# A change to a kernel

A Trainium2 kernel in raw Bass. Each change is traced through the code before it is run; then its result is given, and at the end why.

## The inputs

The reference program's inputs, by name, type and shape:

~~~text
x: float32 [8, 256, 256]
ctx_2048: float32 [8, 77, 512]
mask_BxS2_ik0: int32 [8, 77]
g_xattn: float32 [2]
g_ffn: float32 [2]
L0_xattn_b: float32 [1]
L0_ffn_gate_w: float32 [64, 256]
L0_ffn_gate_bias: float32 [64]
L0_ffn_Wg: float32 [64, 176, 256]
L0_ffn_Wu: float32 [64, 176, 256]
L0_ffn_Wd: float32 [64, 256, 176]
L0_ffn_Sg: float32 [352, 256]
L0_ffn_Su: float32 [352, 256]
L0_ffn_Sd: float32 [256, 352]
L1_xattn_w_qkv: float32 [768, 256]
L1_xattn_w_proj: float32 [256, 256]
L1_xattn_b_proj: float32 [256]
L1_ffn_norm_w: float32 [256]
L1_ffn_w1: float32 [1024, 256]
L1_ffn_w3: float32 [1024, 256]
L1_ffn_w2: float32 [256, 1024]
L1_ffn_gate_w: float32 [8, 256]
L1_ffn_a1: float32 [8, 16, 256]
L1_ffn_b1: float32 [8, 1024, 16]
L1_ffn_a3: float32 [8, 16, 256]
L1_ffn_b3: float32 [8, 1024, 16]
L1_ffn_a2: float32 [8, 16, 1024]
L1_ffn_b2: float32 [8, 256, 16]
~~~

## The kernel

This version passes the check below. Parts that the changes do not touch are left out, as marked.

~~~python
from contextlib import ExitStack
import concourse.bass as bass
from concourse import mybir
F32 = mybir.dt.float32
F32R = mybir.dt.float32r
BF16 = mybir.dt.bfloat16
FP16 = mybir.dt.float16
I32 = mybir.dt.int32
ALU = mybir.AluOpType
ACT = mybir.ActivationFunctionType
AX = mybir.AxisListType.X
P = 128
BATCH, SEQ, D = 8, 256, 256
T = BATCH * SEQ
NT = T // P
TB = SEQ // P
DC = D // P
# ... lines 18 to 26 left out
HPV = 4
GROUPS = H1 // HPV
# ... lines 29 to 32 left out
NG1 = H1 // HG1
# ... lines 34 to 60 left out
AHEAD = 3
# ... lines 62 to 65 left out
class Chain:
    def __init__(self, eng, sem):
        self.eng, self.sem, self.base, self.k = eng, sem, 0, 0
    def at(self, base):
# ... lines 70 to 78 left out
def after(eng, sem, count):
    if not (isinstance(count, int) and count <= 0):
        eng.wait_ge(sem, count)
def bass_flamingo(nc, A, out):
    with ExitStack() as ctx:
# ... lines 84 to 102 left out
        ident = sb("ident", [P, P])
        triE = sb("triE", [P, E1, E1])
        gates = sb("gates", [P, 4])
        tg = sb("tg", [P, 4])
        nS = sb("nS", [P, 2, D])
# ... lines 108 to 166 left out
        with ExitStack() as region:
# ... lines 168 to 177 left out
            wproj = s("wproj", [P, NG1, D])
# ... lines 179 to 182 left out
            rec = s("rec", [P, TB, HPV])
            recX = s("recX", [P, TB, HPV, P // HPV])
# ... lines 185 to 188 left out
            attN = s("attN", [P, NG1, SEQ])
# ... lines 190 to 268 left out
        ps = ctx.enter_context(nc.psum_tensor("ps", [P, 8, 512], F32))
# ... lines 270 to 272 left out
        dve_own, dve_sub, dve_norms, dve_turn, pool_own, pool_turn = (sem(n) for n in ("dve_own", "dve_sub", "dve_norms", "dve_turn", "pool_own", "pool_turn"))
# ... lines 274 to 306 left out
        d_s, d_mx, d_hl, d_nm, d_nd, d_pt, d_exp, d_pv, d_au, d_den, d_rx, d_att, d_pr, d_x = (
            sem(n) for n in ("d_s", "d_mx", "d_hl", "d_nm", "d_nd", "d_pt", "d_exp", "d_pv", "d_au", "d_den", "d_rx", "d_att", "d_pr", "d_x"))
        e_in, e_st, e_sel = (sem(n) for n in ("e_in", "e_st", "e_sel"))
# ... lines 310 to 322 left out
        def col(ap, t):
            return ap[:, bass.ds(t, 1)]
# ... lines 325 to 347 left out
        def table(eng, row, first, n, low, high):
            _, values = nc.values_load_multi_w_load_instructions(
                row[0:1, bass.ds(first, n)], engines=[eng.engine], min_val=low, max_val=high,
                skip_runtime_bounds_check_because="the tables are clamped to these bounds when they are made")
            return values
        EARLY_B, LATE_B = slice(0, NT - 4), slice(NT - 4, NT)
        EARLY_E, LATE_E = slice(0, NT - 2 * TB), slice(NT - 2 * TB, NT)
        def inside(j):
            return not isinstance(j, int) or 0 <= j < NRUN
        def stores_of(q):
            return (NRUN - q + YS - 1) // YS
        STEPS = TB * H1
# ... lines 360 to 366 stand in the diff
            n = len(FIRST_BANKS) if isinstance(b, int) and b == 0 else 1
            return FIRST_BANKS[j % n], j - n
        def unit_needs(j):
            return -1 if j < U_K else ROWS_OF[j][0] + U_K if j in ROWS_OF else 0
# ... lines 371 to 379 stand in the diff
        def group(b, gi):
            return GROUPS * b + gi
        def first_of(n):
            return 2 * n - 1
        def second_of(n):
            return 2 * n
# ... lines 386 to 389 left out
        def den_bank(b, gi):
            return HEAD_BANK if last_batch(b) and gi > 1 else (TB * HPV * gi + DEN_AT + AHEAD) % SCORE_BANKS
        def att_read(b, gi):
            return ATT_STEPS * (NG1 * b + gi // 2) + 1 + gi % 2
        def away_done(b, gi):
            return ATT_STEPS * (NG1 * b + gi // 2) + (ATT_STEPS if gi % 2 else 1)
# ... lines 396 to 414 stand in the diff
            b, k = (b - 1, k + STEPS) if k < 0 else (b + 1, k - STEPS) if k >= STEPS else (b, k)
            return None if isinstance(b, int) and not 0 <= b < BATCH else (b, k)
        def group_at(b, k, steps):
            n = at_step(b, k - steps)
            return (n[0], n[1] // (TB * HPV)) if n and n[1] % (TB * HPV) == 0 else None
        def units_at(b, k, later=0):
            for j, steps in enumerate(UNIT_AT):
                if steps[-1] < STEPS and k - later in steps and to_come(b + 1):
                    yield b + 1, j, steps.index(k - later), len(steps)
                if steps[-1] >= STEPS and k - later + STEPS in steps and not (isinstance(b, int) and (b == 0 or k >= STEPS)):
                    yield b, j, steps.index(k - later + STEPS), len(steps)
        def to_come(b):
            return not isinstance(b, int) or b < BATCH
        def last_batch(b):
            return isinstance(b, int) and b + 1 == BATCH
# ... lines 430 to 449 left out
        def _(sp):
# ... lines 451 to 484 left out
            for q in range(WSLOT - 1):
                sp.wait_ge(w_ld[q], 32)
                sp.sem_inc(w_ready, 1)
            sp.wait_ge(b_er, 1)
            with sp.Fori(1, E0 // WSLOT) as i:
                for q in range(WSLOT):
# ... lines 491 to 495 left out
                    sp.sem_inc(w_ready, 1)
            sp.wait_ge(w_ld[WSLOT - 1], 32 * E0 // WSLOT)
            sp.sem_inc(w_ready, 1)
# ... lines 499 to 501 left out
            for kind in range(2):
                for q in range(HPV):
                    rows, h = (2 * q + kind) * DH1, HPV * kind + q
                    sp.dma_start(wproj[rows:rows + DH1], A["wproj"][h * DH1:(h + 1) * DH1]).then_inc(ld_d, 16)
# ... lines 506 to 524 left out
            def load_values(b):
                if b >= 2:
                    sp.wait_ge(d_pv, H1 * (b - 1))
                for g in range(NG1):
                    for kind in range(2):
                        sp.dma_start(v1[0:NKEY, b % 2, 0, g, kind, :, kind, :], A["ctx"][b][:, D:2 * D].rearrange("k (g e q d) -> g e k q d", g=NG1, e=2, q=HPV)[g, kind]).then_inc(d_cv[b % 2], 16)
            def store_nT(b):
                sp.wait_ge(e_in, e_copied(b, TB - 1))
# ... lines 533 to 583 left out
        def _(pool):
# ... lines 585 to 638 left out
            def gather(b):
                need = pool.value_load(exp_row[0:1, b:b + 1], min_val=1, max_val=E0)
                pool.wait_ge(w_ready, need)
                pool.sem_inc(pool_turn, 1)
# ... lines 643 to 645 left out
                pool.indirect_dma_start(out=xg[:, b % XS, :], out_offset=None, in_=n1_rows,
                                        in_offset=bass.IndirectOffsetOnAxis(ap=idx[:, b:b + 1], axis=0)).then_inc(c_g[b % XS], 16)
# ... lines 648 to 665 left out
            def gather_row(b, s, r, k):
                u = TOPK * (TB * b + r) + k
                q = TB * s + r
                pool.indirect_dma_start(out=yg[:, q, k, :], out_offset=None, in_=y_rows,
                                        in_offset=bass.IndirectOffsetOnAxis(ap=slotG[:, u:u + 1], axis=0)).then_inc(k_half if (b, r) == (0, 1) and k < HALF_ROWS else k_ld[q], 16)
# ... lines 671 to 676 left out
            def gather_in_turn(b, n, step):
# ... lines 678 to 680 left out
                pool.wait_ge(d_mx, step + AHEAD)
                pool.sem_inc(pool_turn, 1)
# ... lines 683 to 687 left out
            own.at(own.k)
# ... lines 689 to 694 left out
            def split(k):
# ... lines 696 to 706 left out
                def part(ap, j):
                    return ap[:, j:j + 1, :] if 6 <= k < 10 else ap[:, j * RAW // 2:(j + 1) * RAW // 2]
                own.step(pool.tensor_tensor(part(low, 0), part(raw, 0), part(high, 0).bitcast(F32), ALU.subtract))
                pool.tensor_tensor(part(low, 1), part(raw, 1), part(high, 1).bitcast(F32), ALU.subtract).then_inc(r_done, 1)
            def e_power(b):
                pool.wait_ge(e_in, E_STEPS * b + E_VE)
                tiles = slice(TB * b, TB * (b + 1))
                pool.tensor_tensor(r0[:, tiles], ve[:, tiles], half[:, tiles], ALU.pow).then_inc(e_in, 1)
            def context(b, r):
                pool.wait_ge(d_ctx, 16 * b + 16)
                if not (isinstance(b, int) and b < 2):
                    pool.wait_ge(d_pt, EXPS * (b - 1))
                    pool.sem_inc(pool_turn, 1)
                rows = kM[0:DKEY, r, :, 0:NKEY]
                pool.tensor_copy(rows, kraw[0:DKEY]).then_inc(d_ck, 1)
                pool.wait_ge(d_ck, CK * b + 1)
                pool.tensor_tensor(ktmp[0:DKEY], rows.bitcast(F32), klow[0:DKEY].unsqueeze(2).broadcast_to([DKEY, HP1, NKEY]), ALU.mult).then_inc(d_ck, 1)
                pool.wait_ge(d_ck, CK * b + 2)
                pool.tensor_tensor(rows, kraw[0:DKEY], ktmp[0:DKEY], ALU.subtract).then_inc(d_ck, 1)
            def add_bias(b):
                pool.wait_ge(d_n, TB * b + TB)
# ... lines 728 to 738 stand in the diff
            def sum_rows(b, r):
                t, q = TB * b + r, TB * (b % 2) + r
                pool.wait_ge(k_ld[q], landed(b, r))
                pool.wait_ge(k_red, 2 * t)
                own.step(pool.tensor_tensor(yg[:, q, 0:2, :], yg[:, q, 0:2, :], yg[:, q, 4:6, :], ALU.add))
                own.link(pool.tensor_tensor(yg[:, q, 2:4, :], yg[:, q, 2:4, :], yg[:, q, 6:8, :], ALU.add))
# ... lines 745 to 747 left out
            def long_work(b, quarter):
# ... lines 749 to 753 left out
                if last_batch(b) and quarter == 1:
                    f_rest_nT(0)
                if last_batch(b) and quarter == 2:
                    f_masks(0)
                if last_batch(b) and quarter == 3:
                    f_rest_lT(0)
            def pool_batch(b, s, i):
# ... lines 761 to 771 left out
                for n in range(TB * TOPK):
                    at = GATHER_STEP * n
                    if to_come(b + 3):
                        gather_in_turn(b + 3, n, STEPS * b + at)
                    if at in SUM_AFTER and b and to_come(b + 2):
                        sum_rows(b + 2, SUM_AFTER.index(at))
                    if at == (FIRST_VE_AT if b == 0 else VE_AT) and to_come(b + 2):
                        power_d(b + 7, slice(s, s + 1))
                    if at == E_POW_AT and b:
# ... lines 781 to 788 stand in the diff
                    own.link(pool.memset(triE[:], 1.0))
                    pool.affine_select(out=triE[:], in_=triE[:], compare_op=ALU.is_gt, fill=0.0, base=0,
                                       pattern=[[1, E1], [-1, E1]], channel_multiplier=0).then_inc(const_ready, 1)
            def f_masks(b):
                pool.wait_ge(e_sel, SEL_DONE + SEL_STEPS * (TB * b >= EARLY_E.stop))
                after(pool, f_low, LOW_STEPS * b)
                tiles = slice(TB * b, TB * (b + 1))
                for kind in range(3):
                    pool.tensor_copy(maskS[:, kind, :, :].rearrange("p t (e r) -> p t e r", e=E1),
                                     selE[:, kind, tiles, :].unsqueeze(3).broadcast_to([P, TB, E1, R1]))
                pool.tensor_copy(maskS[:, 3, :, :], rho[:, tiles].unsqueeze(2).broadcast_to([P, TB, ER])).then_inc(f_low, 1)
# ... lines 800 to 814 left out
            pool.wait_ge(d_zero, ZERO_PIECES)
            context(0, 0)
            for n in range(NORM_GATHERS, TB * TOPK):
                gather_row(1, 1, *divmod(n, TOPK))
            pool.wait_ge(d_gate, 1)
            add_bias(0)
# ... lines 821 to 828 stand in the diff
                f_masks(b)
                f_rest_lT(b)
        @block.scalar
        def _(act):
            act.wait_ge(ld_small, 64)
            act.activation(tg[:], gates[:], ACT.Tanh).then_inc(tanh_ready, 1)
            def a_copy_nT(t, r):
                act.wait_ge(a_t, t + 1)
                after(act, a_s, t - 1)
                act.copy(nT[:, r, :, :], ps[:, 0, 0:D].rearrange("p (c n) -> p c n", c=DC)).then_inc(a_nT, 1)
# ... lines 839 to 842 left out
            def a_copy_pT(t):
                act.wait_ge(a_pt, t + 1)
                after(act, a_o, t)
                for c in range(DC):
                    act.copy(pTA[:, c * HC0:(c + 1) * HC0, :],
# ... lines 848 to 860 left out
            def b_copy_nT(t):
                r = t % 2
                act.wait_ge(b_t, t + 1)
                act.copy(turned(t), ps[:, 3 * r, 0:D].rearrange("p (c n) -> p c n", c=DC)).then_inc(b_nT, 1)
# ... lines 865 to 870 left out
            def s_y_out(t, r, i):
                act.wait_ge(c_dn, t + 1)
                after(act, s_add, t - 1)
                act.activation(yC[:, r, :], ps[:, 6, 0:D], ACT.Copy, scale=tg[:, 2:3]).then_inc(s_y, 1)
            def s_copy_hT(t):
                act.wait_ge(s_th, t + 1)
                after(act, c_dn, t)
                act.copy(hT[:], ps[0:IC, 4, :].rearrange("p (f c n) -> p f c n", f=2, c=2)).then_inc(s_hT, 1)
# ... lines 879 to 882 left out
            def s_step(t, r, i, tiles=()):
                first = isinstance(t, int) and t == 0
                for f in range(2):
# ... lines 886 to 888 left out
                    act.copy(us[:, f, :], ps[:, 2 + f, I0:GU]).then_inc(s_u, 1)
# ... lines 890 to 911 left out
            def c_copy_xT(b, n):
# ... lines 913 to 916 left out
                act.copy(xT[:, n % 2, :, :], ps[:, n % 2, 0:D].rearrange("p (c n) -> p c n", c=DC)).then_inc(c_xT, 1)
            def store_y(b, n):
                act.wait_ge(c_y, b + 1)
                act.dma_start(y_rows[bass.ds(b * P, P), :], yC[:, n % YS, :]).then_inc(c_st[n % YS], 16)
# ... lines 921 to 943 left out
            def l_copy_hT(n):
# ... lines 945 to 948 left out
                act.copy(hT[:], ps[0:IC, 5, :].rearrange("p (f c n) -> p f c n", f=2, c=2)).then_inc(l_hT, 1)
# ... lines 950 to 961 left out
            def d_unit(b, r, j):
# ... lines 963 to 965 left out
                if j < U_K:
                    i = act.copy(nTD[:], two)
                elif j == U_K:
                    i = act.copy(kqh[:, 0, :, :], two)
                elif j == U_V:
                    for kind in range(2):
                        i = act.copy(v1[:, r, 1:3, :, kind, :, kind, :].rearrange("p t g q d -> p (t g) q d"),
                                     ps[:, bank, :].rearrange("p (t e q d) -> p t e q d", t=TB * NG1, e=2, q=HPV)[:, :, kind, :, :])
                elif j == U_Q:
                    i = act.activation(kqh[:, 1, :, :], two, ACT.Copy, scale=float(DH1) ** -0.5)
                else:
                    m, p = ROWS_OF[j]
                    if m:
                        for h in range(2):
                            rows = slice(h * (P // 2), (P // 2, DKEY)[h])
                            i = act.copy(qP[rows, p:p + 2, h, :], ps[rows, bank, :].rearrange("p (c n) -> p c n", c=DC))
                    else:
                        i = act.copy(kM[0:DKEY, r, p:p + 2, NKEY:NK1], ps[0:DKEY, bank, :].rearrange("p (c n) -> p c n", c=DC))
                i.then_inc(d_ea, 1)
            def d_land(b, gi):
                act.wait_ge(d_nm, first_of(group(b, gi) + 1))
                after(act, d_nd, 16 * XROWS * group(b, gi))
                act.copy(nmT[:], ps[0:XROWS * HPV, 4, SEQ:2 * SEQ]).then_inc(d_nm, 1)
            def d_move(b, gi):
                act.wait_ge(d_nm, second_of(group(b, gi) + 1))
                for m in range(XROWS):
                    act.dma_start(qP[DKEY + m:DKEY + m + 1, 2 * gi:2 * gi + 2, :, :].rearrange("p a e n -> p (a e) n").bitcast(F32), nmT[m * HPV:(m + 1) * HPV, :]).then_inc(d_nd, 16)
            def d_exps(b, gi, i):
# ... lines 994 to 999 stand in the diff
                act.copy(attU[:], ps[:, 4, 0:SEQ]).then_inc(d_au, 1)
            def f_high_nT(b, r, i):
                act.wait_ge(f_ld[r], 16 * (i + 1))
                after(act, f_h, FC1 * (b - 1))
                act.copy(nTE[0][:, r, :, :], nA[:, r, :, :]).then_inc(f_nT, 1)
            def f_copy_masks(b, r):
                act.wait_ge(f_low, LOW_STEPS * b + LOW_TURNED)
                after(act, f_out, OUT_STEPS * (b - 1))
                act.copy(maskT[:, r, 0:2, :], ps[:, 6, :].rearrange("p (k n) -> p k n", k=2))
                act.copy(maskT[:, r, 2:4, :], ps[:, 7, :].rearrange("p (k n) -> p k n", k=2)).then_inc(f_low, 1)
            def f_high_lT(b, r):
                act.wait_ge(f_low, LOW_STEPS * b + LOW_CHOSEN)
                after(act, f_d, FC1 * (b - 1))
                act.copy(lT[0][:, r, :, :, :], lF).then_inc(f_low, 1)
            def f_copy_half():
                act.wait_ge(f_half, 1)
                act.wait_ge(d_ck, CK * BATCH)
                act.copy(maskT[:, 0, 0:2, :], ps[:, HEAD_BANK, :].rearrange("p (k n) -> p k n", k=2)).then_inc(f_half, 1)
            def f_copy_rest():
                act.wait_ge(f_low, LOW_TURNED)
                act.copy(maskT[:, 0, 2:4, :], ps[:, HEAD_BANK, :].rearrange("p (k n) -> p k n", k=2)).then_inc(f_low, 1)
# ... lines 1021 to 1023 left out
            def f_head(k):
                if k == SELECT_AT[0]:
                    e_exp(EARLY_E, 0)
                if k == HEAD_HIGH_AT:
# ... lines 1028 to 1030 left out
                if k == HEAD_HALF_AT + 1:
                    f_copy_half()
                if k == HEAD_TURN_AT + 1:
                    f_copy_rest()
                if k == HEAD_COPY_AT:
                    act.wait_ge(d_pt, EXPS * (BATCH - 1))
                    f_high_lT(0, 0)
            def d_step(b, r, k):
                if n := group_at(b, k, MOVE_AT):
                    d_move(*n)
                if n := group_at(b, k, LAND_AT):
                    d_land(*n)
                for i, at in enumerate(BANK_AT):
                    if n := group_at(b, k, at):
# ... lines 1045 to 1050 stand in the diff
                    if part == parts - 1:
                        d_unit(u, r if u is b else 1 - r, j)
            def d_batch(b, r, i):
                for k in range(STEPS):
                    d_step(b, r, k)
            for j in range(UNITS):
                d_unit(0, 0, j)
            batches(act, d_batch)
            for k in range(STEPS, STEPS + TAIL):
# ... lines 1060 to 1065 left out
            def f_high_g(b, f):
# ... lines 1067 to 1070 left out
                act.copy(gT[0][:, f % 2, :, :], gg[:, f % 2, :, :]).then_inc(f_gh, 1)
                act.wait_ge(f_gs, n + 1)
                act.copy(gsT[0][:, f % 2, :], gsum[:, f % 2, :]).then_inc(f_gsh, 1)
            def f_batch(b, r, i):
                for f in range(FC1):
                    if f == LATE_EXP_AT and isinstance(b, int) and b == 0:
                        e_exp(LATE_E, 1)
                    if f == PREP_AT + 1 and not last_batch(b):
                        f_copy_masks(b + 1, 1 - r)
                    f_silu(b, f, False)
                    if f == LOW_AT + 1 and not last_batch(b):
# ... lines 1082 to 1085 left out
                    if f == OUT_AT and not last_batch(b):
# ... lines 1087 to 1091 left out
        def _(pe):
            def mm(o, lhsT, rhs, start, stop, **kw):
                return pe.matmul(o, lhsT, rhs, start=start, stop=stop, **kw)
            def transpose_n(bank, r):
                for c in range(DC):
                    last = pe.transpose(ps[:, bank, c * P:(c + 1) * P], nS[:, r, c * P:(c + 1) * P], ident[:])
                return last
            pe.wait_ge(const_ready, 2)
            two_idents = ident[:].unsqueeze(1).broadcast_to([P, 2, P])
            def keep_busy(bank, n):
                for _ in range(n):
                    mm(ps[:, bank, 0:2 * P], ident[:], two_idents, True, True)
# ... lines 1104 to 1341 left out
            def d_unit(b, j, parts=(0, 1)):
                bank, last_unit = unit_bank(b, j)
                after(pe, d_ea, UNITS * b + last_unit + 1)
                if last_unit in RESTS:
                    pe.wait_ge(d_el, len(RESTS) * b + RESTS.index(last_unit) + 1)
# ... lines 1347 to 1353 left out
                elif j in (U_K, U_Q):
                    at = D if j == U_K else 0
                    for g in parts:
                        for c in range(DC):
                            last = mm(ps[:, bank, g * SEQ:(g + 1) * SEQ], wqkv[:, c, at + g * P:at + (g + 1) * P], nTD[:, c, :], c == 0, c == DC - 1)
                elif j == U_V:
                    for r in parts:
                        for c in range(DC):
                            last = mm(ps[:, bank, r * D:(r + 1) * D], nTD[:, c, r * P:(r + 1) * P], wqkv[:, c, 2 * D:3 * D], c == 0, c == DC - 1)
                else:
                    m, p0 = ROWS_OF[j]
# ... lines 1365 to 1367 left out
                    for e in range(2):
                        p = p0 + e
                        o = ps[:, bank, e * SEQ:(e + 1) * SEQ]
                        mm(o, place[:, 2 - 2 * m, p % NPAR, :], kqh[:, m, p // NPAR, :], True, False)
                        last = mm(o, place[:, 3 - 2 * m, p % NPAR, :], kql[:, m, p // NPAR, :], False, True)
                if 1 in parts:
                    last.then_inc(d_p, 1)
            def d_scores(b, k, s):
                h, t = k // TB, k % TB
                if k % (TB * HPV) == 0:
# ... lines 1378 to 1380 left out
                after(pe, d_mx, STEPS * b + k - SCORE_BANKS + 1)
                mm(ps[:, k % SCORE_BANKS, 0:NKP], qP[0:DKEY, h // 2, h % 2, t * P:(t + 1) * P], kM[0:DKEY, s, h // 2, :], True, True).then_inc(d_s, 1)
            KEYS_AT = (0, NKEY, NKEY + P)
            def d_turn_max(b, gi):
                pe.wait_ge(d_hl, 2 * group(b, gi) + 2)
                after(pe, d_nm, second_of(group(b, gi)))
                after(pe, d_au, group(b, gi) - 1)
                for t in range(TB):
                    last = pe.transpose(ps[0:XROWS * HPV, 4, SEQ + t * P:SEQ + (t + 1) * P], hl[:, gi % 2, t, :, :].rearrange("p x q -> p (x q)").bitcast(F32), ident[:])
                last.then_inc(d_nm, 1)
            def d_across(b, gi, i, s):
                if i == 0:
                    pe.wait_ge(d_nd, 16 * XROWS * (group(b, gi) + 1))
                after(pe, d_exp, EXPS * b + BANKS * gi + i - 2)
                for half in range(2):
                    h, c = HPV * gi + (2 * i + half) // 3, (2 * i + half) % 3
                    last = mm(ps[:, 5 + i % 3, half * SEQ:(half + 1) * SEQ], kM[:, s, h // 2, KEYS_AT[c]:KEYS_AT[c] + P], qP[:, h // 2, h % 2, :], True, True)
                last.then_inc(d_pt, 1)
            def d_values(b, gi, s, i):
# ... lines 1400 to 1402 left out
                after(pe, d_au, group(b, gi))
                after(pe, d_nm, second_of(min(group(b, gi) + 2, GROUPS * BATCH) if isinstance(b, int) else group(b, gi) + 2))
                for c, rows in enumerate((NKEY, P, P)):
                    for q in range(HPV):
                        last = mm(ps[32 * q:32 * (q + 1), 4, 0:SEQ], v1[0:rows, s, c, gi // 2, gi % 2, q, :, :].rearrange("p a d -> p (a d)"),
                                  pT[0:rows, pT_slot(gi, q // 2), q % 2, c, :], c == 0, c == 2, skip_group_check=True)
                        if c == 2:
                            last.then_inc(d_pv, 1)
            def d_dens(b, gi):
                pe.wait_ge(d_au, group(b, gi) + 1)
                after(pe, d_den, second_of(group(b, gi)))
                if den_bank(b, gi) == HEAD_BANK:
                    pe.wait_ge(f_low, LOW_CHOSEN)
                else:
                    pe.wait_ge(d_mx, STEPS * b + TB * HPV * gi + DEN_AT + AHEAD - 1)
                ones_at = ident[:].rearrange("p (q e d) -> p q e d", q=HPV, e=2)
                for t in range(TB):
                    last = mm(ps[:, den_bank(b, gi), NKP + HPV * t:NKP + HPV * (t + 1)], attU[:, t * P:(t + 1) * P], ones_at[:, :, 1 - gi % 2, 0], True, True)
                last.then_inc(d_den, 1)
            def d_return(b, gi):
                pe.wait_ge(d_rx, first_of(group(b, gi) + 1))
                after(pe, d_att, att_read(b, gi - 1) if gi else ATT_STEPS * NG1 * b)
                after(pe, d_x, TB * b)
                if gi and not (isinstance(b, int) and b == 0):
                    pe.wait_ge(e_in, E_STEPS * b)
# ... lines 1428 to 1448 stand in the diff
                for r in range(TB):
                    for c in range(DC):
                        last = mm(ps[:, bank, at + r * E1:at + (r + 1) * E1], nTs[:, c, r * P:(r + 1) * P], ga13[:, c, 0:E1], c == 0, c == DC - 1)
                last.then_inc(e_in, 1)
            def head_masks(kind):
                for j in range(2):
                    for t in range(TB):
                        at = j * SEQ + t * P
                        last = pe.transpose(ps[:, HEAD_BANK, at:at + P], maskS[:, kind + j, t, :], ident[:])
                return last
            def f_head(k):
                if k == HEAD_HALF_AT:
# ... lines 1461 to 1464 left out
                if k == HEAD_TURN_AT:
                    pe.wait_ge(f_half, 2)
                    head_masks(2).then_inc(f_low, 1)
                if k == HEAD_RANKS_AT:
                    f_ranks(0, 0, HEAD_BANK)
            def f_ranks(b, r, bank):
                pe.wait_ge(f_low, LOW_STEPS * b + LOW_COPIED)
                for m in range(2):
                    for c in range(DC):
                        last = mm(ps[:, bank, m * SEQ:(m + 1) * SEQ], ga13[:, c, E1 + m * ER:E1 + (m + 1) * ER],
                                  nA[:, r, c, :], c == 0, c == DC - 1)
                last.then_inc(f_low, 1)
            def split_products(o, stationary, moving, start, stop, **kw):
                for n, (a, b) in enumerate(((0, 0), (0, 1), (1, 0))):
                    last = mm(o, stationary[a], moving[b], start and n == 0, stop and n == 2, **kw)
                return last
            def f_base(b, r, f, m):
                for c in range(DC):
                    split_products(ps[:, f % 4, m * SEQ:(m + 1) * SEQ], [w[:, m, c, f * P:(f + 1) * P] for w in w13],
                                   [n[:, r, c, :] for n in nTE], m == 0 and c == 0, False, skip_group_check=True)
            def d_step(b, s, i, k):
                if n := group_at(b, k, DEN_AT):
                    d_dens(*n)
                if n := at_step(b, k + AHEAD):
                    d_scores(*n, s if k + AHEAD < STEPS else 1 - s)
                if n := group_at(b, k, TURN_AT):
                    d_turn_max(*n)
                for bank, at in enumerate(BANK_AT):
                    if n := group_at(b, k, at):
                        d_across(*n, bank, s if n[0] is b else 1 - s)
                if n := group_at(b, k, VALUES_AT):
                    d_values(*n, s if n[0] is b else 1 - s, i if n[0] is b or s else i - 1)
# ... lines 1497 to 1509 stand in the diff
                    f_head(k)
            def d_batch(b, s, i):
                for k in range(STEPS):
                    d_step(b, s, i, k)
            pe.wait_ge(d_zero, ZERO_PIECES)
            for j in range(UNITS):
                d_unit(0, j)
            for k in range(AHEAD):
# ... lines 1518 to 1523 left out
                    f_base(0, 0, f, m)
            pe.wait_ge(r_done, 12)
            pe.wait_ge(f_nT, NT_LOW)
            pe.wait_ge(d_mx, STEPS * BATCH)
            for k in range(STEPS, STEPS + TAIL):
# ... lines 1529 to 1541 stand in the diff
            def late_turn():
                pe.wait_ge(e_in, E_STEPS * (BATCH - 1) + E_NORMED[1])
                for r in range(TB):
                    for c in range(DC):
                        last = pe.transpose(ps[:, 6, r * D + c * P:r * D + (c + 1) * P], nS[:, r, c * P:(c + 1) * P], ident[:])
                    last.then_inc(e_in, 1)
            def f_masks(b):
                if isinstance(b, int) and b == 1:
                    pe.wait_ge(e_in, E_STEPS * BATCH)
                pe.wait_ge(f_low, LOW_STEPS * b + LOW_MASKS)
                for kind in range(4):
                    for t in range(TB):
                        at = (kind % 2) * SEQ + t * P
                        last = pe.transpose(ps[:, 6 + kind // 2, at:at + P], maskS[:, kind, t, :], ident[:])
                last.then_inc(f_low, 1)
            def f_low_rank(r, f, m, which):
                return split_products(ps[:, f % 4, m * SEQ:(m + 1) * SEQ], [w[:, m, f * P:(f + 1) * P] for w in b13],
                                      [n[:, r, which, m, :] for n in lT], False, True, skip_group_check=True)
# ... lines 1560 to 1569 left out
            def f_free(b, f):
                if f == 0:
                    pe.wait_ge(f_nT, NT_STEPS * b + NT_LOW)
                if f == 3 and isinstance(b, int) and b == 0:
                    pe.wait_ge(d_x, NT)
# ... lines 1575 to 1580 left out
            def f_down(b, f):
# ... lines 1582 to 1589 left out
                for t in range(TB):
                    last = split_products(ps[:, 4, t * D:(t + 1) * D], [g[:, f % 2, t * P:(t + 1) * P] for g in gsT],
                                          [w[:, f, ER:ER + D] for w in aw2], f == 0 and t == 0, False, skip_group_check=True)
                last.then_inc(f_dn, 1)
            def f_low_out(b):
                pe.wait_ge(f_out, OUT_STEPS * b + OUT_ADDED)
                for t in range(TB):
                    last = mm(ps[:, 4, t * D:(t + 1) * D], um[:, 0, t * P:(t + 1) * P], b2T[:], False, True, skip_group_check=True)
# ... lines 1598 to 1622 left out
        def _(dve):
# ... lines 1624 to 1697 left out
            def a_step(t, r, i):
# ... lines 1699 to 1712 left out
                dve.tensor_tensor(oA[:], o[:, :, 0:DH0], recA[:].unsqueeze(2).broadcast_to([P, H0, DH0]), ALU.mult).then_inc(a_od, 1)
# ... lines 1714 to 1757 left out
            def choose(tiles):
# ... lines 1759 to 1798 left out
                dve.tensor_tensor(rw_, rw_, ssum_.unsqueeze(2).broadcast_to([P, nt, E0]), ALU.mult).then_inc(b_rw, 1)
# ... lines 1800 to 1871 left out
            def c_step(j, i, n):
                dve.wait_ge(c_g[n % XS], 16 * (turn(i, n, XS) + 1))
                after(dve, c_y, j - XS + 1)
                dve.tensor_scalar(wS[:, n % XS:n % XS + 1], xg[:, n % XS, bass.ds(D - 1 + regs["expert"][n], 1)], 0.0, None, ALU.add).then_inc(c_w, 1)
# ... lines 1876 to 1883 left out
            def clear(n):
# ... lines 1885 to 1896 left out
                elif n == 11:
                    dve.tensor_reduce(rec[:], ident[:].rearrange("p (q e d) -> p e q d", q=HPV, e=2), AX, ALU.add).then_inc(d_zero, 1)
                elif n == 12:
                    dve.wait_ge(d_zero, n)
                    dve.tensor_reduce(halves[:], rec[:], AX, ALU.add).then_inc(d_zero, 1)
# ... lines 1902 to 1908 left out
            def e_ve_in(b):
# ... lines 1910 to 1913 left out
                dve.tensor_scalar(ve[:, tiles], rr[:, tiles], LN_EPS * RMS_EPS, None, ALU.add).then_inc(e_in, 1)
# ... lines 1915 to 1917 left out
            def e_norm(b, r):
                dve.wait_ge(d_p, min(UNITS * (b + 2) + 1, UNITS * BATCH))
                after(dve, e_in, E_STEPS * b)
                norm(TB * b + r, r, rr).then_inc(e_in, 1)
            def e_copy(b, r, bank, at):
                dve.wait_ge(e_in, e_turned(b, r))
                after(dve, e_st, 16 * b)
                dve.wait_ge(ld_e, 16 * 5)
                dve.tensor_tensor(nTs[:, :, r * P:(r + 1) * P], ps[:, bank, at:at + D].rearrange("p (c n) -> p c n", c=DC),
                                  nwP[:].unsqueeze(2).broadcast_to([P, DC, P]), ALU.mult).then_inc(e_in, 1)
            def e_take(b, bank, at):
                dve.wait_ge(e_in, E_STEPS * b + E_LOGITS)
                dve.tensor_copy(lg[:, TB * b:TB * (b + 1), :], ps[:, bank, at:at + TB * E1].rearrange("p (t e) -> p t e", t=TB)).then_inc(e_in, 1)
            def select(tiles, phase, gt, eq, part):
# ... lines 1932 to 1938 left out
                if part == 0:
                    dve.wait_ge(e_in, E_STEPS * (tiles.stop // TB))
# ... lines 1941 to 1987 left out
            def d_sum(b, s, r):
                t = TB * b + r
                sub.at(sum_step(b) + r)
                dve.wait_ge(k_red, 2 * t + 2)
                dve.scalar_tensor_tensor(out=x[:, bass.ds(t, 1), :], in0=ysum[:, TB * s + r, None, :], scalar=tg[:, 2:3],
                                         in1=x[:, bass.ds(t, 1), :], op0=ALU.mult, op1=ALU.add).then_inc(k_used, 1)
                dve.wait_ge(k_used, t + 1)
                sub.step(dve.bn_stats(stD[:, s, r, :], x[:, bass.ds(t, 1), :].rearrange("p t d -> p (t d)")))
            def d_ve(b, s):
                sub.at(sum_step(b) + TB)
# ... lines 1998 to 2002 left out
            def d_rstd(b, s):
                sub.at(sum_step(b) + 2 * TB)
                newton(pow_ready, b + 5, r0D[:, s, :], r1D[:, s, :], veD[:, s, :], rstdD[:, s, :], 1.0, sub)
            def d_norm(b, s):
                for r in range(TB):
                    after(dve, d_p, UNITS * (b - 1) + 1)
                    after(dve, e_in, E_STEPS * (b - 2))
                    dve.tensor_scalar(nS[:, r, None, :], x[:, bass.ds(TB * b + r, 1), :], mvD[:, s, r, 0:1],
                                      rstdD[:, s, r:r + 1], ALU.subtract, ALU.mult).then_inc(d_n, 1)
            def d_rest(b, j):
                dve.wait_ge(d_ea, UNITS * b + j + 1)
                m = int(j == U_Q)
# ... lines 2015 to 2017 left out
            def d_max(b, k):
                gi, q, t = k // TB // HPV, k // TB % HPV, k % TB
                dve.wait_ge(d_s, STEPS * b + k + 1)
                dve.tensor_reduce(nmx[:, gi % 2, t, q:q + 1], ps[:, k % SCORE_BANKS, 0:NK1], AX, ALU.max, negate=True).then_inc(d_mx, 1)
            def d_split_max(b, gi):
                n = group(b, gi)
                dve.wait_ge(d_mx, STEPS * b + TB * HPV * (gi + 1))
# ... lines 2025 to 2028 left out
            def d_recs(b, gi):
                dve.wait_ge(d_den, first_of(group(b, gi) + 1))
                if n := at_step(b, TB * HPV * gi + DEN_AT + AHEAD):
                    dve.wait_ge(d_s, STEPS * n[0] + n[1] + 1)
                after(dve, d_rx, first_of(group(b, gi)) if not isinstance(b, int) or group(b, gi) else 0)
                dve.reciprocal(rec[:].rearrange("p t h -> p (t h)"), ps[:, den_bank(b, gi), NKP:NKP + TB * HPV]).then_inc(d_den, 1)
            def d_att_out(b, gi):
                g, kind = divmod(gi, 2)
                dve.wait_ge(d_rx, second_of(group(b, gi) + 1))
                if kind == 0:
                    after(dve, d_pr, TB * b)
                dve.scalar_tensor_tensor(out=attU[:] if kind else attN[:, g, :], in0=attU[:], scalar=halves[:, kind:kind + 1],
                                         in1=ps[:, 3, 0:SEQ], op0=ALU.mult, op1=ALU.mult).then_inc(d_att, 1)
                if kind:
                    dve.wait_ge(d_att, att_read(b, gi))
                    dve.tensor_tensor(attN[:, g, :], attN[:, g, :], attU[:], ALU.add).then_inc(d_att, 1)
# ... lines 2045 to 2053 stand in the diff
            def second_batch(k):
                if k in SECOND_REDUCE_AT:
                    d_reduce(1, 1, *divmod(SECOND_REDUCE_AT.index(k), 2))
                for r in range(TB):
                    if k == SECOND_SUMS_AT[r]:
                        d_sum(1, 1, r)
# ... lines 2060 to 2063 left out
            def e_step(b, k):
                if k == E_VE_AT:
                    e_ve_in(b)
                if k == E_RSTD_AT:
                    e_rstd(b)
                for r in range(TB):
# ... lines 2070 to 2076 stand in the diff
                dve.wait_ge(f_low, LOW_STEPS * b + LOW_RANKS)
                both = ps[:, bank, :].rearrange("p (m n) -> p m n", m=2)
                for which, kind in enumerate((0, 2)):
                    last = dve.tensor_tensor(lF[:, which, :, :], both, maskT[:, r, kind, None, :].broadcast_to([P, 2, SEQ]), ALU.mult)
                last.then_inc(f_low, 1)
            def d_step(b, k):
                if n := group_at(b, k, DEN_AT):
                    d_recs(*n)
                if n := at_step(b, k + AHEAD):
                    d_max(*n)
                if n := group_at(b, k, SPLIT_AT):
                    d_split_max(*n)
                if n := group_at(b, k, ATT_AT):
                    d_att_out(*n)
            def d_batch(b, r, i):
                for k in range(STEPS):
# ... lines 2093 to 2095 left out
                    if k == (SECOND_NORM_AT if b == 0 else 0) and not last_batch(b):
                        d_norm(b + 1, 1 - r)
                    if to_come(b + 2):
                        reduce_at, sums_at, ve_at = (FIRST_REDUCE_AT, FIRST_SUMS_AT, FIRST_VE_AT) if b == 0 else (REDUCE_AT, SUMS_AT, VE_AT)
                        if k in reduce_at and b == 0:
                            d_reduce(b + 2, r, *divmod(reduce_at.index(k), 2))
                        if k in sums_at:
                            d_sum(b + 2, r, sums_at.index(k))
# ... lines 2104 to 2107 left out
                    for t in range(TB):
                        if k == RES_AT[t] and not (isinstance(b, int) and b == 0):
# ... lines 2110 to 2112 left out
                    if last_batch(b):
                        if k == SELECT_AT[0]:
                            dve.wait_ge(d_p, UNITS * BATCH)
                            dve.wait_ge(d_pt, EXPS * (BATCH - 1))
                        if k in SELECT_AT:
                            select(EARLY_E, 0, gtE, eqE, SELECT_AT.index(k))
                        if k == HEAD_LOW_AT:
                            f_low_in(0, 0, HEAD_BANK)
                    for j in RESTS:
                        if k == UNIT_AT[j][-1] + 2 and not last_batch(b):
                            d_rest(b + 1, j)
            dve.tensor_scalar(bproj[:], bproj[:], tg[:, 1:2], None, ALU.mult).then_inc(d_gate, 1)
# ... lines 2125 to 2127 left out
            def l_sum(n):
                t = NEARLY + n
                dve.wait_ge(l_dn, n + 1)
                dve.scalar_tensor_tensor(out=x[:, t:t + 1, :], in0=ps[:, 6 + n % 2, None, 0:D], scalar=tg[:, 2:3],
# ... lines 2132 to 2150 left out
            def d_first(b):
                for part in range(2):
                    d_reduce(b, b, 0, part)
# ... lines 2154 to 2159 left out
            d_norm(0, 0)
            for j in RESTS:
                d_rest(0, j)
            for k in range(AHEAD):
                d_max(0, k)
            for b in range(BATCH):
                d_batch(b, b % 2, b // 2)
            for k in range(STEPS, STEPS + TAIL):
                d_step(BATCH - 1, k)
            for t in range(TB):
                d_residual(BATCH - 1, t)
            e_ve_in(BATCH - 1)
            e_rstd(BATCH - 1)
            for r in range(TB):
                e_norm(BATCH - 1, r)
            total[0] += NT
            def f_gated(b, f, second):
                n = chunk(b, f)
# ... lines 2178 to 2201 left out
            def f_result(b):
                dve.wait_ge(f_out, OUT_STEPS * b + OUT_DONE)
                after(dve, o_st, 16 * b)
                for r in range(TB):
                    t = TB * b + r
                    dve.scalar_tensor_tensor(out=yE[:, r, None, :], in0=ps[:, 4, None, r * D:(r + 1) * D], scalar=wE[:, 0, bass.ds(t, 1)],
                                             in1=x[:, bass.ds(t, 1), :], op0=ALU.mult, op1=ALU.add).then_inc(f_y, 1)
            def f_batch(b, r, i):
                for f in range(FC1):
                    if isinstance(b, int) and b == 0:
                        for s in range(TB):
                            if f == LATE_TURN_AT + 1:
                                e_copy(BATCH - 1, s, 6, s * D)
                        if f == LATE_LOGITS_AT + 1:
                            e_take(BATCH - 1, 7, 0)
                        for part in LATE_SELECT_AT.get(f, ()):
                            select(LATE_E, 1, gtL, eqL, part)
                    if f == OUT_AT and not (isinstance(b, int) and b == 0):
                        f_low_mid(b - 1, 1 - r)
                    if f == LOW_AT + 1 and not last_batch(b):
                        f_low_in(b + 1, 1 - r, 6)
# ... lines 2223 to 2244 left out
        for part in range(3):
# ... lines 2246 to 2297 left out
~~~

## The check

Each version is built for the chip and then run in the instruction-level simulator with its race detector on. The run must end, and the outputs must be finite and agree with the reference within bounds. A version can fail by a data race, a semaphore race, a deadlock, NaN or inf, wrong values, a read of memory that it has not written, or a refusal by the build. The simulator fills memory that was never written with NaN and refuses most reads of bytes that still belong to an earlier tile. The race detector takes semaphore waits and drains, with what follows from them, as order. Queue order serves between TensorE's matmuls and transposes, except in the row-tile case below; on another engine it does not order a compute instruction's write after an earlier compute instruction's read, whatever the distance. It also counts as data races, when nothing orders them, two engines on one PSUM bank and 32-partition quadrant, reads included; two matmuls from different row tiles of one tiling mode into one bank and quadrant; and two Pool instructions in which different Q7 cores both read or both write the same 16 partitions, the cores being counted from each operand's start partition. A wait on an engine's compute instruction covers its earlier compute instructions. Most reads of SBUF or PSUM bytes last written under another tensor's name are refused, padding included.

## Change 1, to the kernel above

~~~diff
--- before.py
+++ after.py
@@ -360,7 +360,7 @@
         CK = 3
         U_K, U_Q, U_V = 1, 2, 5
         ROWS_OF = {3: (0, 0), 4: (1, 0), 6: (0, 2), 7: (1, 2), 8: (0, 4), 9: (0, 6), 10: (1, 4), 11: (1, 6)}
-        UNIT_AT = ((11,), (13, 14), (16, 17), (19,), (21,), (23, 24), (26,), (28,), (33,), (35,), (37,), (40,))
+        UNIT_AT = ((13,), (14, 15), (16, 17), (20,), (22,), (23, 24), (26,), (28,), (33,), (35,), (37,), (44,))
         RESTS = (U_K, U_Q)
         FIRST_BANKS = (2, 5, 6)
         def unit_bank(b, j):
@@ -371,9 +371,9 @@
         def rows_units(h0):
             return max(j for j, (_, p) in ROWS_OF.items() if 2 * p <= h0)
         SCORE_BANKS = 2
-        TURN_AT, LAND_AT, MOVE_AT = 6, 7, 8
-        BANK_AT = (10, 11, 12, 14, 15, 16)
-        VALUES_AT, AWAY_AT, DEN_AT, SPREAD_AT, RETURN_AT, ATT_AT = 18, 19, 21, 22, 24, 25
+        TURN_AT, LAND_AT, MOVE_AT = 7, 8, 9
+        BANK_AT = (12, 13, 14, 16, 17, 18)
+        VALUES_AT, AWAY_AT, DEN_AT, SPREAD_AT, RETURN_AT, ATT_AT = 20, 21, 23, 24, 26, 27
         SPLIT_AT = 5
         TAIL = (GROUPS - 1) * TB * HPV + ATT_AT + 1 - STEPS
         ATT_STEPS = 3
@@ -396,19 +396,19 @@
         REDUCE_AT, SUMS_AT, VE_AT, RSTD_AT = (9, 11, 14, 16), (13, 15), 20, 28
         FIRST_REDUCE_AT, FIRST_SUMS_AT, FIRST_VE_AT = (11, 13, 16, 18), (15, 20), 22
         SECOND_REDUCE_AT, SECOND_SUMS_AT, SECOND_VE_AT, SECOND_RSTD_AT, SECOND_NORM_AT = (0, 1, 2, 3), (4, 4), 5, 8, 9
-        PROJ_AT, RES_AT = ((18, 19), (20, 21)), (20, 22)
-        E_VE_AT, E_POW_AT, E_RSTD_AT, E_NORM_AT = 22, 24, 25, (26, 26)
-        E_TURN_AT, E_COPY_AT, E_LOGITS_AT, E_TAKE_AT = (27, 29), (28, 30), 31, 31
+        PROJ_AT, RES_AT = (20, 21), (22, 23)
+        E_VE_AT, E_POW_AT, E_RSTD_AT, E_NORM_AT = 23, 24, 26, (26, 27)
+        E_TURN_AT, E_COPY_AT, E_LOGITS_AT, E_TAKE_AT = 28, (29, 29), 30, 31
         ZERO_PIECES = 13
-        SELECT_AT = tuple(range(10, 21))
-        HEAD_HIGH_AT, HEAD_HALF_AT, HEAD_TURN_AT, HEAD_RANKS_AT, HEAD_LOW_AT, HEAD_COPY_AT = 13, 25, 27, 29, 31, 33
+        SELECT_AT = tuple(range(14, 25))
+        HEAD_HIGH_AT, HEAD_HALF_AT, HEAD_TURN_AT, HEAD_RANKS_AT, HEAD_LOW_AT, HEAD_COPY_AT = 14, 28, 30, 32, 34, 36
         HEAD_BANK = 2
         E_VE, E_POW, E_NORMED, E_LOGITS, E_TAKEN, E_STEPS = 1, 2, (3, 4), 9, 10, 10
         SEL_LESS, SEL_EXP, SEL_DONE, SEL_STEPS = 1, 2, 3, 3
         def e_turned(b, r):
-            return E_STEPS * b + (6 if last_batch(b) else 5 + 2 * r)
+            return E_STEPS * b + 6
         def e_copied(b, r):
-            return E_STEPS * b + (7 + r if last_batch(b) else 6 + 2 * r)
+            return E_STEPS * b + 7 + r
         LATE_TURN_AT, LATE_LOGITS_AT, LATE_EXP_AT = 1, 2, 5
         LATE_SELECT_AT = {4: (0,), 5: (1, 2, 3), 6: (4, 5, 6), 7: (7, 8, 9, 10)}
         def at_step(b, k):
@@ -728,11 +728,6 @@
                 for r in range(TB):
                     rows = x[:, bass.ds(TB * b + r, 1), :].rearrange("p t d -> p (t d)")
                     pool.tensor_tensor(rows, rows, bproj[:], ALU.add).then_inc(d_bias, 1)
-            def spread_rec(b, gi):
-                pool.wait_ge(d_den, second_of(group(b, gi) + 1))
-                after(pool, d_rx, second_of(group(b, gi)))
-                pool.sem_inc(pool_turn, 1)
-                pool.tensor_copy(recX[:], rec[:].unsqueeze(3).broadcast_to([P, TB, HPV, P // HPV])).then_inc(d_rx, 1)
             GATHER_STEP = STEPS // (TB * TOPK)
             SUM_AFTER = (6, 10)
             CONTEXT_AT = 10
@@ -781,8 +776,6 @@
                         e_power(b - 1)
                     if at == CONTEXT_AT and b and to_come(b + 1):
                         context(b + 1, 1 - s)
-                    if n_at := group_at(b, at, SPREAD_AT):
-                        spread_rec(*n_at)
                     if (n + 1) % 4 == 0:
                         long_work(b, n // 4)
                 if b == BATCH - 2:
@@ -821,8 +814,6 @@
             context(1, 1)
             for b in range(BATCH):
                 pool_batch(b, b % 2, b // 2)
-            for gi in range(2, GROUPS):
-                spread_rec(BATCH - 1, gi)
             e_power(BATCH - 1)
             for b in range(1, BATCH):
                 f_rest_nT(b)
@@ -994,6 +985,10 @@
                 act.wait_ge(d_pt, EXPS * b + BANKS * gi + i + 1)
                 after(act, d_pv, H1 * b + HPV * (gi if i >= 3 else gi - 1))
                 act.activation(pT_bank(gi, i), ps[:, 5 + i % 3, :], ACT.Exp).then_inc(d_exp, 1)
+            def d_spread(b, gi):
+                act.wait_ge(d_den, second_of(group(b, gi) + 1))
+                after(act, d_rx, second_of(group(b, gi)))
+                act.copy(recX[:], rec[:].unsqueeze(3).broadcast_to([P, TB, HPV, P // HPV])).then_inc(d_rx, 1)
             def d_away(b, gi):
                 act.wait_ge(d_pv, H1 * b + HPV * (gi + 1))
                 after(act, d_att, away_done(b, gi - 1) if gi else ATT_STEPS * NG1 * b)
@@ -1045,6 +1040,8 @@
                         d_exps(*n, i)
                 if n := group_at(b, k, AWAY_AT):
                     d_away(*n)
+                if n := group_at(b, k, SPREAD_AT):
+                    d_spread(*n)
                 if last_batch(b):
                     f_head(k)
                 for u, j, part, parts in units_at(b, k, 1):
@@ -1428,21 +1425,20 @@
                 for t in range(TB):
                     last = pe.transpose(ps[:, 3, t * P:(t + 1) * P], recX[:, t, :, :].rearrange("p h n -> p (h n)"), ident[:])
                 last.then_inc(d_rx, 1)
-            def d_project(b, t, part):
-                if part == 0:
-                    pe.wait_ge(d_att, ATT_STEPS * NG1 * (b + 1))
-                    after(pe, d_x, TB * b + t)
-                for g in range(part * NG1 // 2, (part + 1) * NG1 // 2):
-                    last = mm(ps[:, 3, D:2 * D], attN[:, g, t * P:(t + 1) * P], wproj[:, g, :], g == 0, g == NG1 - 1)
-                if part:
-                    last.then_inc(d_pr, 1)
-            def e_turn(b, r):
-                pe.wait_ge(e_in, E_STEPS * b + E_NORMED[1] if r == 0 else e_copied(b, 0))
+            def d_project(b, t):
+                pe.wait_ge(d_att, ATT_STEPS * NG1 * (b + 1))
+                after(pe, d_x, TB * b)
+                for g in range(NG1):
+                    last = mm(ps[:, 3, t * D:(t + 1) * D], attN[:, g, t * P:(t + 1) * P], wproj[:, g, :], g == 0, g == NG1 - 1, skip_group_check=True)
+                last.then_inc(d_pr, 1)
+            def e_turn(b):
+                pe.wait_ge(e_in, E_STEPS * b + E_NORMED[1])
                 pe.wait_ge(d_x, TB * (b + 1))
                 pe.wait_ge(d_att, att_read(b + 1, 0))
-                for c in range(DC):
-                    last = pe.transpose(ps[:, 3, D + c * P:D + (c + 1) * P], nS[:, r, c * P:(c + 1) * P], ident[:])
-                last.then_inc(e_in, 1)
+                for r in range(TB):
+                    for c in range(DC):
+                        last = pe.transpose(ps[:, 3, r * D + c * P:r * D + (c + 1) * P], nS[:, r, c * P:(c + 1) * P], ident[:])
+                    last.then_inc(e_in, 1)
             def e_logits(b, bank, at):
                 pe.wait_ge(ld_e, 16 * 5)
                 pe.wait_ge(e_in, e_copied(b, TB - 1))
@@ -1497,13 +1493,13 @@
                 if n := group_at(b, k, RETURN_AT):
                     d_return(*n)
                 for t in range(TB):
-                    if k in PROJ_AT[t] and not (isinstance(b, int) and b == 0):
-                        d_project(b - 1, t, PROJ_AT[t].index(k))
+                    if k == PROJ_AT[t] and not (isinstance(b, int) and b == 0):
+                        d_project(b - 1, t)
                 for u, j, part, parts in units_at(b, k):
                     d_unit(u, j, (part,) if parts > 1 else (0, 1))
                 if not (isinstance(b, int) and b == 0):
-                    if k in E_TURN_AT:
-                        e_turn(b - 1, E_TURN_AT.index(k))
+                    if k == E_TURN_AT:
+                        e_turn(b - 1)
                     if k == E_LOGITS_AT:
                         e_logits(b - 1, 3, D)
                 if last_batch(b):
@@ -1529,13 +1525,11 @@
                 d_step(BATCH - 1, 1, (BATCH - 1) // 2, k)
                 if k in BASE_AT:
                     f_base(0, 0, *divmod(BASE_AT.index(k), 2))
-            d_project(BATCH - 1, 0, 0)
-            d_project(BATCH - 1, 0, 1)
             pe.wait_ge(f_low, LOW_CHOSEN)
             pe.wait_ge(d_den, second_of(GROUPS * BATCH))
             first_base(2)
-            d_project(BATCH - 1, 1, 0)
-            d_project(BATCH - 1, 1, 1)
+            for t in range(TB):
+                d_project(BATCH - 1, t)
             pe.wait_ge(d_exp, EXPS * BATCH)
             pe.wait_ge(d_au, GROUPS * BATCH)
             pe.wait_ge(d_nm, second_of(GROUPS * BATCH))
@@ -2045,9 +2039,9 @@
             def d_residual(b, r):
                 t = TB * b + r
                 own.at(total[0] + t)
-                dve.wait_ge(d_pr, t + 1)
+                dve.wait_ge(d_pr, TB * (b + 1))
                 dve.wait_ge(d_bias, t + 1)
-                dve.scalar_tensor_tensor(out=x[:, bass.ds(t, 1), :], in0=ps[:, 3, None, D:2 * D], scalar=tg[:, 1:2],
+                dve.scalar_tensor_tensor(out=x[:, bass.ds(t, 1), :], in0=ps[:, 3, None, r * D:(r + 1) * D], scalar=tg[:, 1:2],
                                          in1=x[:, bass.ds(t, 1), :], op0=ALU.mult, op1=ALU.add).then_inc(d_x, 1)
                 dve.wait_ge(d_x, t + 1)
                 own.step(tile_stats(t))
@@ -2070,7 +2064,7 @@
                     if k == E_NORM_AT[r]:
                         e_norm(b, r)
                     if k == E_COPY_AT[r]:
-                        e_copy(b, r, 3, D)
+                        e_copy(b, r, 3, r * D)
                 if k == E_TAKE_AT:
                     e_take(b, 3, D)
             def f_low_in(b, r, bank):
~~~

### Trace

1. Hunks in order.
- UNIT_AT: steps of the unit matmuls, of their ScalarE copies and of DVE's d_rest (bank 2, d_p, d_ea, d_el, nTD, kqh, kql, v1, qP, kM).
- TURN_AT to ATT_AT: each group's chain is one or two steps later (bank 0, banks 3 to 7, and bank 2 in the last batch; d_nm, d_pt, d_pv, d_au, d_den, d_rx, d_att). TAIL follows ATT_AT.
- PROJ_AT, RES_AT, E_*: projection and router steps. SELECT_AT and HEAD_*: last-batch steps (bank 2, f_low, f_half, e_sel). e_turned and e_copied: e_in values.
- spread_rec leaves Pool, its two call sites and a pool_turn increment with it; d_spread appears on ScalarE (rec, recX, d_den, d_rx).
- d_project and e_turn: bank 3, both halves at once. PE loop and tail calls adapted. d_residual and e_copy: bank 3 columns r*D, with d_pr waited for both tiles.

2. Sizes. `ROWS_OF` reaches pair 6 plus 1, so there are 8 head pairs and H1 = 16. `STEPS = TB * H1` = 2*16 = 32, GROUPS = 4, a group is 8 steps. The gather loop agrees: 32 // (2*8) = 2, and VE_AT, E_POW_AT and CONTEXT_AT are even. NG1 = 2, as `gi // 2` indexes attN. TAIL = 24 + 27 + 1 - 32 = 20, so the tail covers steps 32 to 51.

3. Units: does one come too late for its reader? Unit 11 (query pairs 6, 7) is at 44, so step 12 of its own batch, copied by ScalarE at 13. Scores for head 12 are k = 24, issued at step 21. Unit 10 is at step 5 and head 8 is issued at 13. Unit 0 of the next batch is at 13 and needs `UNITS * b + last_unit + 1` copies, the last being unit 11's copy at ScalarE step 13. That copy follows d_exps of step 13, whose PE across comes before the units in the same PE step. No cycle. Overwriting qP: across (b, 3) ends at 18 + 24 = 42, before unit 11 at 44; across (b, 0) ends at 18, before unit 4 at 22. The ScalarE wait in d_unit is among the lines left out, so only the step order is checked here.

4. Bank 4. Values of group gi are at 20 + 8gi and wait for the landing of group gi+1 at 16 + 8gi. Turn_max of gi+2 is at 23 + 8gi and waits for d_au of group gi, away at 21 + 8gi. Both are satisfiable in issue order, and `after(pe, d_au, group(b, gi) - 1)` keeps PE off the bank while ScalarE reads it.

5. Bank 3. Group 3 of b-1 multiplies at 51, step 19; d_project of b-1 is at 20 and 21 and waits for `ATT_STEPS * NG1 * (b + 1)`. Does the residual of tile 0 read while tile 1 is written? `dve.wait_ge(d_pr, TB * (b + 1))` closes that. The second start flag clears bits over the whole bank, but tile 0's group is already complete, so its data stays. d_return(b, 0) at 26 waits for `d_x` = TB*b. e_turn at 28 waits for att_read(b, 0), made by DVE at 27. d_return(b, 1) at step 34 waits for e_in = 10b, which is e_take at 31.

6. e_in. Per batch: VE 1, POW 2, norms 3 and 4, turns 5 and 6, copies 7 and 8, logits 9, taken 10. e_copied(b, 1) = 10b + 8 as before, and both copies wait for 10b + 6, so no value is met by two histories. nS: e_norm(b-1) at 26 waits for unit 0 of b+1, issued at 13.

7. d_spread. rec is written by DVE and d_den's second increment announces it; `after(act, d_rx, second_of(group(b, gi)))` waits until PE has transposed the old recX. An SBUF copy with a broadcast source is plain ScalarE work. d_return waits for first_of. The chain 23, 24, 26, 27 closes. The one removed pool_turn increment per group: no printed line waits on pool_turn, and unseen lines cannot be judged.

8. HEAD steps, last batch. SELECT_AT is 14 to 24, inside 0 to 31; its waits d_p = 96 (unit 11 at step 12) and d_pt (across at step 10) are met. HEAD_HALF 28 and HEAD_TURN 30 on PE are inside the batch. HEAD_RANKS is 32: PE's `d_step` holds `if last_batch(b): ... f_head(k)`, and the PE tail calls d_step for 32 to 51, so the ranks are issued. HEAD_COPY 36 on ScalarE sits in its d_step too; the tail body there is left out, but 33 was already beyond 31.

9. HEAD_LOW_AT = 34 on DVE: who calls it? The test `if k == HEAD_LOW_AT: f_low_in(0, 0, HEAD_BANK)` stands in d_batch, under `for k in range(STEPS)`, so k is 0 to 31. The old value 31 was the last trip; 34 is never reached. The DVE tail is `for k in range(STEPS, STEPS + TAIL): d_step(BATCH - 1, k)`, and DVE's d_step holds only d_recs, d_max, d_split_max and d_att_out. The other printed f_low_in is `f_low_in(b + 1, 1 - r, 6)` in the later f_batch. So f_low_in for batch 0 is dropped from the program.

10. Consequence. f_low_in waits for LOW_RANKS and its `last.then_inc(f_low, 1)` is what carries f_low from the ranks to LOW_CHOSEN. f_low stays at LOW_RANKS. On ScalarE, `f_high_lT(0, 0)` waits for LOW_CHOSEN. On PE, d_dens(7, 2) at step 16 + 23 = 39 has den_bank = HEAD_BANK, so it would have to pass `pe.wait_ge(f_low, LOW_CHOSEN)` and cannot. DVE's d_recs(7, 2) then waits on d_den for ever, and f_batch, which holds the later increments, lies behind it on DVE. Could another engine lift f_low? The next printed increments (f_high_lT, masks of batch 1) come after LOW_CHOSEN or after d_x-dependent work in the queues; Pool's next f_masks(1) comes with `after(pool, f_low, LOW_STEPS * b)`, a full round. Nothing does.

11. Weighing. Bank 3 sharing and the ScalarE spread appear ordered by the waits in steps 5 and 7. The dropped f_low_in is certain on every schedule: PE, ScalarE and DVE stall in the last batch's tail. The forecast is a hang on f_low.

Verdict before the run: it deadlocks (chance of passing: 3 in 100).

### Result

The version deadlocked.

~~~text
DeadlockException: Deadlock detected!
simulate(): machine quiescent with 39 timeline(s) still parked — deadlock:
  core 0 I-17781: parked on SemWait { wait: SyncWait { sync_type: semaphore, id: 213, ant_name: Some("d_el"), wait_mode: sem_ge_imm, wait_value: Some(3), wait_reg: None }, receive_overhead_ns: 29 }
  core 0 I-22676: parked on SemWait { wait: SyncWait { sync_type: semaphore, id: 214, ant_name: Some("d_s"), wait_mode: sem_ge_imm, wait_value: Some(21), wait_reg: None }, receive_overhead_ns: 7 }
[cut]
~~~

## Trying a fix

PE waits for `d_el` 3 = 2*1+0+1: unit 2 of batch 1, whose predecessor is `U_K`. DVE waits for `d_s` 21, the maximum of score 20. `UNIT_AT` put unit 1 at (14, 15), so DVE reaches `d_rest(1, 1)` at 15+2 = 17, behind that maximum. PE meets unit 2 at 16 and issues score 20 only at 17: a cycle. Unit 2 must start at 17 or later and end by 18, as unit 3 at 20 needs its rest; (17, 18) keeps the other moves. Two more moves run past the batch. `DEN_AT` 23 makes `d_dens(7, 1)` want `d_mx` 224+33 = 257 of 256, and leaves its bank-0 reciprocal possibly unordered before `f_base`. `HEAD_LOW_AT` 34 is unreachable in DVE's `d_batch`, as step 9 found.

~~~diff
--- before.py
+++ after.py
@@ -361,5 +361,5 @@
         U_K, U_Q, U_V = 1, 2, 5
         ROWS_OF = {3: (0, 0), 4: (1, 0), 6: (0, 2), 7: (1, 2), 8: (0, 4), 9: (0, 6), 10: (1, 4), 11: (1, 6)}
-        UNIT_AT = ((13,), (14, 15), (16, 17), (20,), (22,), (23, 24), (26,), (28,), (33,), (35,), (37,), (44,))
+        UNIT_AT = ((13,), (14, 15), (17, 18), (20,), (22,), (23, 24), (26,), (28,), (33,), (35,), (37,), (44,))
         RESTS = (U_K, U_Q)
         FIRST_BANKS = (2, 5, 6)
@@ -1412,5 +1412,6 @@
                     pe.wait_ge(f_low, LOW_CHOSEN)
                 else:
-                    pe.wait_ge(d_mx, STEPS * b + TB * HPV * gi + DEN_AT + AHEAD - 1)
+                    need = STEPS * b + TB * HPV * gi + DEN_AT + AHEAD - 1
+                    pe.wait_ge(d_mx, min(need, STEPS * BATCH) if isinstance(b, int) else need)
                 ones_at = ident[:].rearrange("p (q e d) -> p q e d", q=HPV, e=2)
                 for t in range(TB):
@@ -1522,4 +1523,5 @@
             pe.wait_ge(f_nT, NT_LOW)
             pe.wait_ge(d_mx, STEPS * BATCH)
+            pe.wait_ge(d_den, second_of(group(BATCH - 1, 1) + 1))
             for k in range(STEPS, STEPS + TAIL):
                 d_step(BATCH - 1, 1, (BATCH - 1) // 2, k)
@@ -2111,6 +2113,4 @@
                         if k in SELECT_AT:
                             select(EARLY_E, 0, gtE, eqE, SELECT_AT.index(k))
-                        if k == HEAD_LOW_AT:
-                            f_low_in(0, 0, HEAD_BANK)
                     for j in RESTS:
                         if k == UNIT_AT[j][-1] + 2 and not last_batch(b):
@@ -2161,4 +2161,6 @@
             for k in range(STEPS, STEPS + TAIL):
                 d_step(BATCH - 1, k)
+                if k == HEAD_LOW_AT:
+                    f_low_in(0, 0, HEAD_BANK)
             for t in range(TB):
                 d_residual(BATCH - 1, t)
~~~

Rest 1 now falls at DVE step 17 and rest 2 at 20, and scores 20 and 23 come before units 2 and 3 in the same PE steps, so both waits can be met. The capped `d_mx` count is reachable, the added `d_den` wait is met at DVE step 31, and `f_low_in` runs at tail step 34 before PE's dens at 39. Left-out waits in units, head and tail may still hide another stall or race. Chance of passing: 66 in 100.

The patched version passed the check.

The run confirms that the patched version passes; it was not run on a chip. The patch cures all three stalls and gives up only unit 2's old steps. "must start at 17 or later" holds only with unit 1 and `d_rest` left in place. Putting unit 1 alone back at `(13, 14)` would not mend it: unit 0 is now at 13 too, so PE would wait in step 13 for the copy of unit 0. ScalarE makes that copy in its step 14, behind a `d_exps` that needs the `d_across` of PE's step 14. The added `d_den` wait guesses at the left-out `BASE_AT` and may be more order than needed. No hunk ran alone.

## Why change 1 failed

The rule is the code's: each engine's issue order plus its waits. The predecessor comes from `return FIRST_BANKS[j % n], j - n`, and its rest from `UNIT_AT[j][-1] + 2`, so a unit behind `U_K` or `U_Q` may not start before that step. Before the change unit 1 ended at 14. Its rest came at DVE step 16 and needed only score 19, which PE issues in step 16 ahead of its units.

For the later two, a wait may not ask for more increments than the program makes, and a call must stand in a loop that reaches its step. Before the change `d_dens(7, 1)` asked for 224 + 8 + 21 + 3 - 1 = 255, and `HEAD_LOW_AT` was 31, the last trip of `d_batch`.

A chip, with in-order waits, would hang too.

The trace in hindsight. The deadlock was right, but by a wrong cause: step 9's dropped `f_low_in` is real, yet batch 0 hangs first. The patched version adds that call to the DVE tail.

Step 3 checked units 0, 4, 10 and 11 but not unit 2 against `d_rest`.

Step 7, "The chain 23, 24, 26, 27 closes", is false for the last batch: `d_dens(7, 1)` waits for `d_mx` 257, and only 256 arrive. The patched version caps the wait.

Step 8, "so the ranks are issued", is false: PE stops in batch 0, and by the code the wait for 257, at PE step 8 + 23 = 31, would also stop it before step 32.

Step 10, "f_low stays at LOW_RANKS", is false: PE stops in batch 0, before the ranks.

Step 11, "stall in the last batch's tail" and "a hang on f_low", is false: the hang is in batch 0, on `d_el`.

That each of the two later faults hangs alone follows from the code; no run tested it.

To carry over. When steps of a hand-made schedule move, check each unit's wait on another engine's side work against the step of that work and what its engine must finish first; recount cumulative wait values for the last batch, and check that each moved step is still inside the loop that tests for it.
